# A change to a kernel

A Trainium2 kernel in raw Bass. Each change is traced through the code before it is run; then its result is given, and at the end why.

## The inputs

From the reference program:

~~~python
kernel_name = 'mk_sandwich_d2_jaxref_r8_e1aa6a'
~~~

The reference program's inputs, by name, type and shape:

~~~text
L0_attn_x: float32 [2, 1024, 512]
L0_attn_w_q: float32 [512, 512]
L0_attn_w_k: float32 [512, 512]
L0_attn_w_v: float32 [512, 512]
L0_attn_w_o: float32 [512, 512]
L0_ffn_gate_w: int32 [1376, 512]
L0_ffn_gate_s: float32 [1376, 1]
L0_ffn_up_w: int32 [1376, 512]
L0_ffn_up_s: float32 [1376, 1]
L0_ffn_down_w: int32 [512, 1376]
L0_ffn_down_s: float32 [512, 1]
L1_attn_Wqkv: float32 [512, 544]
L1_attn_Wo: float32 [512, 512]
L1_ffn_W: float32 [512, 512]
L1_ffn_b: float32 [512]
L1_ffn_A: float32 [8, 512, 16]
L1_ffn_B: float32 [8, 16, 512]
L1_ffn_p_scores: float32 [8]
~~~

## The kernel

This version passes the check below. Parts that the changes do not touch are left out, as marked.

~~~python
import itertools
from contextlib import ExitStack
import numpy as np
import concourse.bass as bass
from concourse import mybir
F32 = mybir.dt.float32
F32R = mybir.dt.float32r
BF16 = mybir.dt.bfloat16
I32 = mybir.dt.int32
ALU = mybir.AluOpType
ACT = mybir.ActivationFunctionType
AX = mybir.AxisListType
P = 128
BATCH, SEQ, D = 2, 1024, 512
TOK = BATCH * SEQ
NT = TOK // P
DC = D // P
BLK = 512
NB = TOK // BLK
TB = BLK // P
HEADS, HD = 32, 16
GH = 4
NG = HEADS // GH
ITS = BATCH * NG
HALF = 512
KT = SEQ // P
QT = HALF // P
SCALE = HD ** -0.5
FF = 1376
# ... lines 30 to 32 left out
ER = 128
# ... lines 34 to 37 left out
ALIBI = 4
SHIFT = 2
SIDE = 64
SIDES = P // SIDE
GS = GH // SIDES
LEAD = 3400
ROW_FIXED, STEP_FIXED = 140, 370
LOWEST = -3.0e38
JUNK = 8
# ... lines 47 to 49 left out
        first = kt * P - half * HALF
# ... lines 51 to 57 left out
def split_product(pe, out, left, right, start, stop):
    pe.matmul(out, left[0], right[0], start=start, stop=False)
    pe.matmul(out, left[0], right[1], start=False, stop=False)
    return pe.matmul(out, left[1], right[0], start=False, stop=stop)
class Norm:
    def __init__(self, sb, ps, sems, tag, buffers=2, blocks=2):
# ... lines 64 to 66 left out
        self.low = sb(f"xlT{tag}", [P, buffers, DC, BLK], F32R)
# ... lines 68 to 73 left out
        self.summed, self.meaned, self.padded, self.rooted, self.inverted, self.normed = (
            sems(n) for n in ("ln_stats", "ln_mean", "ln_var_eps", "ln_root", "ln_rstd", "ln_out"))
        self.turned, self.high_out, self.ready = sems("xn_turned"), sems("xhT_ready"), sems("xT_ready")
    def parts(self, nb, c, cols=slice(0, BLK)):
        b = nb % self.buffers
        return self.high[:, b, c, cols], self.low[:, b, c, cols]
def load_block(sp, n, x, nb, free=None):
    if nb:
        sp.wait_ge(n.loaded, 16 * nb)
    if free:
        sp.wait_ge(*free)
    sp.dma_start(n.x[:, nb % n.blocks, :, :], x[BLK * nb:BLK * (nb + 1), :].rearrange("(t p) d -> p t d", p=P)
                 ).then_inc(n.loaded, 16)
# ... lines 87 to 104 left out
def norm_vector(dve, n, nb):
    norm_stats(dve, n, nb)
    norm_apply(dve, n, nb)
def norm_root(act, n, nb):
    act.wait_ge(n.padded, nb + 1)
    act.activation(n.rstd[:, :], n.mv[:, :, 1], ACT.Sqrt).then_inc(n.rooted, 1)
def norm_turn(pe, n, ident, nb, tiles=range(TB)):
    for i in tiles:
# ... lines 113 to 116 left out
        for c in range(DC):
            ins = pe.transpose(n.tp[:, i % 2, c, :], n.xn[:, i, c * P:(c + 1) * P], ident[:, :])
        ins.then_inc(n.turned, 1)
def norm_high(act, n, nb, tiles=range(TB)):
    for i in tiles:
        t = TB * nb + i
        act.wait_ge(n.turned, t + 1)
        act.activation(n.high[:, nb % n.buffers, :, i * P:(i + 1) * P], n.tp[:, i % 2, :, :],
                       ACT.Copy).then_inc(n.high_out, 1)
def norm_low(dve, n, nb, tiles=range(TB)):
    for i in tiles:
        t = TB * nb + i
        dve.wait_ge(n.high_out, t + 1)
        cols = slice(i * P, (i + 1) * P)
# ... lines 131 to 137 stand in the diff
        self.loaded = {k: sems(f"{k}_loaded") for k in aps}
# ... lines 139 to 145 stand in the diff
            sp.dma_start(self.raw[k][:, :, :], ap.rearrange("(c p) e -> p c e", p=P)).then_inc(self.loaded[k], 16)
    def split_high(self, act, keys):
        for k in keys:
            act.wait_ge(self.loaded[k], 16)
            for c in range(self.chunks[k]):
                act.activation(self.high[k][:, c, :], self.raw[k][:, c, :], ACT.Copy).then_inc(self.high_out, 1)
    def split_low(self, dve, keys):
        for k in keys:
            for c in range(self.chunks[k]):
                dve.wait_ge(self.high_out, self.count(k) - self.chunks[k] + c + 1)
                dve.tensor_tensor(self.low[k][:, c, :], self.raw[k][:, c, :], self.high[k][:, c, :].bitcast(F32),
                                  ALU.subtract).then_inc(self.ready, 1)
    def split_piece(self, pool, i):
        k = self.order[0]
        if i == 0:
            pool.wait_ge(self.loaded[k], 16)
        pool.tensor_copy(self.high[k][:, i, :], self.raw[k][:, i, :]).then_inc(self.high_out, 1)
# ... lines 163 to 168 stand in the diff
        return self.high[k][:, c, cols], self.low[k][:, c, cols]
def store_block(sp, r, n, out, nb):
    sp.wait_ge(r.added, TB * (nb + 1))
    if nb:
        sp.wait_ge(r.stored, 16 * nb)
# ... lines 174 to 176 left out
    nb = NB - 1
# ... lines 178 to 183 left out
    def __init__(self, sb, sems, tag, buffers=1):
# ... lines 185 to 189 left out
        self.summed, self.meaned, self.padded, self.rooted, self.inverted, self.normed, self.added = (
            sems(n) for n in ("y_stats", "y_mean", "y_var_eps", "y_root", "y_rstd", "y_normed", "x_added"))
        self.stored = sems("x_stored")
# ... lines 193 to 206 left out
def block_residual_apply(dve, r, nb):
# ... lines 208 to 210 left out
    for i in range(TB):
        dve.tensor_scalar(r.tile(nb, i), r.tile(nb, i), r.mv[:, i, 0:1], r.rstd[:, i:i + 1],
                          ALU.subtract, ALU.mult).then_inc(r.normed, 1)
def block_residual_add(pool, r, n, nb):
    for i in range(TB):
# ... lines 216 to 403 stand in the diff
    def key_width(half, qt):
        return (half * QT + qt + 1) * P if causal else SEQ
    TURNS = 2 * ITS
    UNITS = GH * QT
# ... lines 408 to 410 left out
    units = [(t, qt, h) for t in range(TURNS) for qt in range(QT) for h in by_side]
# ... lines 412 to 415 left out
        ahead = max(done[UNITS * (t + 1) - 1] - rate * max(ends[first_of[t] - 1] - LEAD if t else 0, 0) for t in range(3))
        at = [[] for _ in steps]
        before = []
# ... lines 419 to 422 left out
    before, units_at = plan_units()
    slot_of, slot_before = [], []
    holder, at = {}, 0
# ... lines 426 to 428 left out
        banks = [(at + j) % 4 for j in range(wide)]
# ... lines 430 to 433 left out
    def row_parts(t, qt):
        width = key_width(t % 2, qt)
        return [(a, min(a + HALF, width)) for a in range(0, width, HALF)]
    def step_order(i):
        _, _, _, first, diagonal = steps[i]
# ... lines 439 to 466 left out
    for t in range(TURNS):
        i = max([j for j, ns in enumerate(units_at) if any(units[n][0] == t for n in ns)], default=-1)
# ... lines 469 to 474 stand in the diff
        takes += [("max", t, 0) for t in turn_after.get(i, ())]
    where = {take: n for n, take in enumerate(takes)}
    exps_of = [[where["exp", i, h] for h in range(GH)] for i in range(len(steps))]
    n_loads = 16 * SIDES * (2 * len(Q_PARTS) + (1 if causal else 0))
    n_rows = 16 * SHIFT * SIDES
    def place(t):
        it, half = divmod(t, 2)
        at = slice(SIDE * (it % 2), SIDE * (it % 2) + SIDE)
        cols = slice(SEQ * (it // NG) + HALF * half, SEQ * (it // NG) + HALF * half + HALF)
        return at, it % NG // 2, cols, pair_of(t) % 4
# ... lines 485 to 493 stand in the diff
                    engine.dma_start(kst[dst, buf, :, :].bitcast(F32), kparts(b, it, u)).then_inc(stacks, 16)
                if causal:
                    engine.dma_start(qst[SIDE * u + MAIN:SIDE * u + top, buf, :, :, :].bitcast(F32),
                                     bias_q(it, u)).then_inc(stacks, 16)
        @block.sync
        def _(sp):
            def load_v(it):
                sp.dma_start(vload[:, :, :, :].rearrange("p k h d -> p k (h d)"), vrows(it)).then_inc(v_in, 16)
            def max_rows(t):
# ... lines 503 to 535 left out
            def spread_inverse(t):
                at, _, _, slot = place(t)
# ... lines 538 to 542 left out
            def after_rows(t):
# ... lines 544 to 546 left out
                    fetch(t - 4)
                if 0 <= t - 6 < TURNS:
# ... lines 549 to 570 stand in the diff
                    sp.wait_ge(stacks, n_loads * (it + 2))
                    load_stacks(sp, it + 2)
# ... lines 573 to 578 left out
        def _(pool):
# ... lines 580 to 589 left out
            def divide(t):
                _, chunk, cols, slot = place(t)
                pool.wait_ge(o_moved, 16 * (t + 1))
                pool.wait_ge(i_spread, 16 * (t + 1))
                pool.tensor_tensor(out.on[:, chunk, cols], packed[:, slot, :], inverse[:, slot, :],
                                   ALU.mult).then_inc(divided, 1)
            def after_split(t):
                if t >= 8 and t // 2 % 2:
# ... lines 598 to 607 stand in the diff
            for t in early_turns:
                split_max(t)
# ... lines 610 to 614 left out
                if i - first_of[2 * it] == 1 and it < ITS - 1:
                    spread(it + 1)
# ... lines 617 to 622 stand in the diff
            def take_max(t):
                n = where["max", t, 0]
                act.wait_ge(st_made, n + 1)
                if t:
                    act.wait_ge(m_rows, n_rows * t)
                turned = st_ps[0:UNITS, n % n_st, 0:P]
                act.activation(mparts[:, 0, :], turned, ACT.Copy, scale=-1.0).then_inc(m_high, 1)
                act.activation(mrow[:, :], turned, ACT.Copy, scale=-1.0).then_inc(st_used, 1)
            def exps(i):
                first = steps[i][3]
                order = heads_of(i)
                for h in order:
                    n = where["exp", i, h]
                    act.wait_ge(st_made, n + 1)
                    if h == order[0] and i >= ring:
                        act.wait_ge(pv_done, i - ring + 1)
                    act.activation(probs[:, (i % ring) * GH + h, first:HALF], st_ps[:, n % n_st, first:HALF],
                                   ACT.Exp).then_inc(st_used, 1)
            def copy_o(t):
                act.wait_ge(pv_done, first_of[t + 1])
# ... lines 643 to 651 stand in the diff
                    copy_o(2 * it + half - 1)
                for t in turn_after.get(i, ()):
                    take_max(t)
# ... lines 655 to 658 left out
        def _(dve):
            def maximum(n):
# ... lines 661 to 674 left out
            def copy_o(t):
# ... lines 676 to 678 left out
                dve.tensor_copy(ob[:, t % 3, :], o_ps[:, :]).then_inc(o_out, 1)
            def invert(t):
                dve.wait_ge(s_moved, 16 * (t + 1))
# ... lines 682 to 689 stand in the diff
                if i - 1 == first_of[2 * it + half] and 2 * it + half >= 5:
                    invert(2 * it + half - 5)
                if not causal and kt == 0 and i:
# ... lines 693 to 699 left out
        def _(pe):
            def row_scores(n, part):
# ... lines 702 to 731 left out
            def turn_max(t):
                n = where["max", t, 0]
                pe.wait_ge(maxed, UNITS * (t + 1))
                if n >= n_st:
                    pe.wait_ge(st_used, n - n_st + 1)
                pe.matmul(st_ps[0:UNITS, n % n_st, 0:P], maxes[:, t % 2, :], ident[:, :],
                          start=True, stop=True).then_inc(st_made, 1)
            def values(i):
                it, half, kt, first, _ = steps[i]
# ... lines 741 to 745 left out
                pe.wait_ge(st_used, max(exps_of[i]) + 1)
                for h in range(GH):
# ... lines 748 to 759 stand in the diff
                for kind, *which in step_order(i):
                    if kind == "row":
                        row_scores(*which)
# ... lines 763 to 768 left out
                for t in turn_after.get(i, ()):
                    turn_max(t)
# ... lines 771 to 781 stand in the diff
        self.mv = sb(f"ymv{tag}", [P, 2, 2], F32)
        self.rstd = sb(f"yrstd{tag}", [P, 2], F32)
        self.yn = sb(f"yn{tag}", [P, 2, D], F32)
        self.x_loaded, self.high_out, self.ready, self.made = (sems(n) for n in (
            "x_loaded", "ohT_ready", "oT_ready", "y_made"))
        self.summed, self.meaned, self.padded, self.rooted, self.normed, self.added, self.stored = (sems(n) for n in (
            "y_stats", "y_mean", "y_var_eps", "y_rstd", "y_normed", "x_added", "x_stored"))
    def load(self, sp, nb):
        sp.dma_start(self.xt[:, nb % 2, :, :], self.x[BLK * nb:BLK * (nb + 1), :].rearrange("(t p) d -> p t d", p=P)
                     ).then_inc(self.x_loaded, 16)
    def sync(self, sp):
        for nb in range(NB):
# ... lines 794 to 806 left out
    def store(self, sp, nb):
        sp.dma_start(self.x_out[BLK * nb:BLK * (nb + 1), :].rearrange("(t p) d -> p t d", p=P), self.xt[:, nb % 2, :, :]
                     ).then_inc(self.stored, 16)
# ... lines 810 to 819 left out
    def scalar(self, act, divided, turns):
        for t in range(NT):
            if t % (NT // BATCH) == 0:
                act.wait_ge(divided, turns * (t // (NT // BATCH) + 1))
            if t >= 3:
                act.wait_ge(self.made, t - 2)
            act.activation(self.onh[:, t % 3, :, :], self.on[:, :, t * P:(t + 1) * P], ACT.Copy).then_inc(self.high_out, 1)
    def vector(self, dve, y_ps):
        def low(t):
            dve.wait_ge(self.high_out, t + 1)
            if t >= 3:
                dve.wait_ge(self.made, t - 2)
            dve.tensor_tensor(self.onl[:, t % 3, :, :], self.on[:, :, t * P:(t + 1) * P],
                              self.onh[:, t % 3, :, :].bitcast(F32), ALU.subtract).then_inc(self.ready, 1)
# ... lines 834 to 898 left out
        src = down_w[j0 * P:min(j1 * P, FF), :].rearrange("(j p) d -> p j d", p=k)
# ... lines 900 to 909 left out
    first, second = (0, 1), (2, 3)
# ... lines 911 to 915 left out
        rows, middle, cols = pieces[i][1].shape
# ... lines 917 to 939 left out
        def _(pool):
            for nb in range(NB):
                block_residual_add(pool, r, n, nb)
# ... lines 943 to 979 left out
            def low(which):
                for i in which:
                    dve.wait_ge(w_high, i + 1)
                    dve.tensor_tensor(pieces[i][2], landing(i), pieces[i][1].bitcast(F32),
                                      ALU.subtract).then_inc(w_low, 1)
# ... lines 985 to 1061 left out
def adapter_ffn(nc, sb, ps, sems, tag, x, out, ident, w_ap, b_ap, a_ap, bm_ap, p_ap):
# ... lines 1063 to 1080 left out
    with nc.Block() as block:
# ... lines 1082 to 1094 left out
        def _(pool):
            for nb in range(NB):
                block_residual_add(pool, r, n, nb)
# ... lines 1098 to 1192 left out
        def _(pe):
            norm_turn(pe, n, ident, 0)
            for nb in range(NB):
# ... lines 1196 to 1206 left out
                for i in range(TB):
# ... lines 1208 to 1211 left out
                    for c in range(DC):
                        ins = split_product(pe, z_ps[:, t % 2, :], n.parts(nb, c, cols),
# ... lines 1214 to 1218 left out
                    split_product(pe, m_ps[:, t % 2, :], (uh[:, nb % 2, cols], ul[:, nb % 2, cols]),
                                  w.parts("bm", 0, slice(0, D)), True, True).then_inc(m_made, 1)
                    if i in (1, 2) and nb < NB - 1:
                        norm_turn(pe, n, ident, nb + 1, range(2 * i - 2, 2 * i))
def build(nc, x, w_q, w_k, w_v, w_o, gate_w, gate_s, up_w, up_s, down_w, down_s, wqkv, wo1, w1, b1, a1, bm1,
          p1, ident_in, ramp_in, halves_in, masks_in, power_in, fixed_k, bias_q_in, out):
# ... lines 1225 to 1231 stand in the diff
        turns = [nc.dram_tensor(f"turns{l}", (2 * ITS, GH, 2, HD, HALF), F32, kind="Internal").ap() for l in range(2)]
        inverses = [nc.dram_tensor(f"inverses{l}", (2 * ITS, GH, HALF), F32, kind="Internal").ap() for l in range(2)]
        q_parts = [nc.dram_tensor(f"q_parts{l}", (2, ITS, GH * HD, SEQ), F32, kind="Internal").ap() for l in range(2)]
        k_parts = [nc.dram_tensor("k_parts0", (2, ITS, GH * HD, SEQ), F32, kind="Internal").ap(),
                   nc.dram_tensor("k_parts1", (2, BATCH, HD, SEQ), F32, kind="Internal").ap()]
        bias_copy = nc.dram_tensor("bias_copy", (NG, SIDES, ALIBI, 2, GS * HALF), F32, kind="Internal").ap()
        v_rows = [nc.dram_tensor("v_rows0", (ITS, P, KT, GH * HD), F32, kind="Internal").ap(),
                  nc.dram_tensor("v_rows1", (BATCH, P, KT, HD), F32, kind="Internal").ap()]
        def one(i):
            return slice(i, i + 1) if isinstance(i, int) else bass.ds(i, 1)
# ... lines 1242 to 1257 left out
        def phase():
# ... lines 1259 to 1261 left out
            def sb(name, shape, dt):
                return ctx.enter_context(nc.sbuf_tensor(name, shape, dt))
            def ps(name, shape, dt):
                return ctx.enter_context(nc.psum_tensor(name, shape, dt))
            def sems(name):
                mine.append(nc.alloc_semaphore(f"{name}_{number}"))
                return mine[-1]
# ... lines 1269 to 1272 left out
            return ctx, sb, ps, sems
        out0 = [("split", "q", j * P, 0, P, SCALE, store_parts(q_parts[0], j)) for j in range(DC)]
        out0 += [("split", "k", j * P, 0, P, 1.0, store_parts(k_parts[0], j)) for j in range(DC)]
        out0 += [("v", "v", 0, D, False, store_v0) for _ in range(TB)]
        kv = HEADS * HD + 2 * HD - P
# ... lines 1278 to 1312 stand in the diff
                    gated_ffn(nc, sb, ps, sems, "D", xs[1], xs[2], ident, gate_w, gate_s, up_w, up_s, down_w, down_s)
                else:
                    adapter_ffn(nc, sb, ps, sems, "I", xs[3], xs[4], ident, w1, b1, a1, bm1, p1)
def shape_constants():
# ... lines 1317 to 1319 left out
    def parts(a):
        high = rounded(a)
        return [high, rounded(a.astype(np.float32) - high)]
    later = np.arange(P)[None, :] > np.arange(P)[:, None]
    mask = np.where(later, np.float32(-1e30), np.float32(0))
    ramp = np.zeros((P, SEQ), np.float32)
    ramp[:, SEQ - P:] = mask
    row = np.arange(P) % SIDE
    halves = np.stack([np.eye(P)[SIDE * a + row] for a in range(2)], 1)
    masks = np.stack([mask.T[SIDE * a + row] for a in range(2)], 1)
# ... lines 1330 to 1335 left out
    bias_q = q_rows.reshape(ALIBI, NG, SIDES, GS, 2, HALF).transpose(1, 2, 0, 4, 3, 5)
# ... lines 1337 to 1340 left out
def kernel(**inputs):
# ... lines 1342 to 1360 left out
    for name, v in arrays.items():
        v = np.ascontiguousarray(v)
        in_map[f"in_{name}"] = v
        args.append(nc.dram_tensor(f"in_{name}", v.shape, mybir.dt.from_np(v.dtype), kind="ExternalInput").ap())
    args.append(nc.dram_tensor("out_0", (TOK, D), F32, kind="ExternalOutput").ap())
# ... lines 1366 to 1368 left out
~~~

## The check

Each version is built for the chip and then run in the instruction-level simulator with its race detector on. The run must end, and the outputs must be finite and agree with the reference within bounds. A version can fail by a data race, a semaphore race, a deadlock, NaN or inf, wrong values, a read of memory that it has not written, or a refusal by the build. The simulator fills memory that was never written with NaN and refuses most reads of bytes that still belong to an earlier tile.

## Change 1, to the kernel above

~~~diff
--- before.py
+++ after.py
@@ -131,7 +131,7 @@
         dve.tensor_tensor(n.low[:, nb % n.buffers, :, cols], n.tp[:, i % 2, :, :],
                           n.high[:, nb % n.buffers, :, cols].bitcast(F32), ALU.subtract).then_inc(n.ready, 1)
 class Weights:
-    def __init__(self, sb, sems, tag, aps):
+    def __init__(self, sb, sems, tag, aps, raws=None):
         self.raw, self.high, self.low, self.order = {}, {}, {}, list(aps)
         self.aps = aps
         self.chunks = {k: ap.shape[0] // P for k, ap in aps.items()}
@@ -139,7 +139,7 @@
         self.high_out, self.ready = sems("weights_high"), sems("weights_ready")
         for k, ap in aps.items():
             shape = [P, ap.shape[0] // P, ap.shape[1]]
-            self.raw[k] = sb(f"{k}_raw{tag}", shape, F32)
+            self.raw[k] = (raws or sb)(f"{k}_raw{tag}", shape, F32)
             self.high[k], self.low[k] = (sb(f"{k}_{x}{tag}", shape, F32R) for x in ("high", "low"))
     def load(self, sp):
         for k, ap in self.aps.items():
@@ -163,6 +163,9 @@
         pool.wait_ge(self.high_out, i + 1)
         pool.tensor_tensor(self.low[k][:, i, :], self.raw[k][:, i, :], self.high[k][:, i, :].bitcast(F32),
                            ALU.subtract).then_inc(self.ready, 1)
+    @property
+    def total(self):
+        return self.count(self.order[-1])
     def count(self, k):
         return sum(self.chunks[o] for o in self.order[:self.order.index(k) + 1])
     def parts(self, k, c, cols):
@@ -216,188 +219,190 @@
         pool.wait_ge(r.normed, TB * nb + i + 1)
         x = n.x[:, nb % n.blocks, i, :]
         pool.tensor_tensor(x, x, r.tile(nb, i), ALU.add).then_inc(r.added, 1)
-def project(nc, sb, ps, sems, tag, x, ident, w_aps, outputs, constants=(), copies=()):
-    n_out = len(outputs)
-    splits = [u for u, o in enumerate(outputs) if o[0] == "split"]
-    vs = [u for u, o in enumerate(outputs) if o[0] == "v"]
-    ns, nv = len(splits), len(vs)
-    assert splits == list(range(ns)) and vs
-    n = Norm(sb, ps, sems, tag)
-    parts = sb(f"parts{tag}", [P, ns, 2, BLK], F32R)
-    turned_v = outputs[vs[0]][4]
-    vrows = slice(outputs[vs[0]][2], P)
-    vwide = outputs[vs[0]][3] if turned_v else D
-    vout = sb(f"vout{tag}", [P, TB, vwide // 2 if turned_v else D], F32)
-    vt = sb(f"vt{tag}", [P, BLK], F32) if turned_v else None
-    vt_out = sems("v_rows_ready")
-    w = Weights(sb, sems, tag, w_aps)
-    acc = ps(f"acc_ps{tag}", [P, 6, BLK], F32)
-    made = sems("product_made")
-    hi_out, low_out = sems("part0_ready"), sems("parts_ready")
-    v_out, const_loaded, copied = sems("v_ready"), sems("constants_loaded"), sems("copies_made")
-    stored = [sems(f"stored{i}") for i in range(3)]
-    assert n_out % 3 == 0
-    def stores(u, nb):
-        return stored[u % 3], 16 * (nb * (n_out // 3) + u // 3 + 1)
-    def bank_free(u, nb, first):
-        if u < 6 and first:
-            return None
-        q, b = (u - 6, nb) if u >= 6 else (n_out + u - 6, nb - 1)
-        return (low_out, b * ns + splits.index(q) + 1) if q in splits else (v_out, b * nv + vs.index(q) + 1)
-    with nc.Block() as block:
-        @block.sync
-        def _(sp):
-            load_block(sp, n, x, 0)
-            for dst, src in constants:
-                sp.dma_start(dst, src).then_inc(const_loaded, 16)
-            w.load(sp)
-            load_block(sp, n, x, 1)
-            def store(nb, first):
-                for u, o in enumerate(outputs):
-                    if u in splits:
-                        s = splits.index(u)
-                        sp.wait_ge(low_out, nb * ns + s + 1)
-                        src = parts[o[3]:o[3] + o[4], s, :, :].bitcast(F32)
-                    else:
-                        s = vs.index(u)
-                        sp.wait_ge(v_out, nb * nv + s + 1)
-                        src = vout[:, :, :] if o[4] else vout[:, s, :].rearrange("p (g c) -> p g c", g=NG)
-                    if not (first and u < 3):
-                        sp.wait_ge(*(stores(u - 3, nb) if u >= 3 else stores(n_out + u - 3, nb - 1)))
-                    sp.dma_start(o[-1](nb, s), src).then_inc(stored[u % 3], 16)
-            for nb in range(NB):
-                if nb + 2 < NB:
-                    load_block(sp, n, x, nb + 2, (n.normed, TB * (nb + 1)))
-                store(nb, nb == 0)
-            for u in range(n_out - 3, n_out):
-                sp.wait_ge(*stores(u, NB - 1))
-        @block.vector
-        def _(dve):
-            def lows(nb, which):
-                for s in which:
-                    u = splits[s]
-                    o = outputs[u]
-                    rows = slice(o[3], o[3] + o[4])
-                    dve.wait_ge(hi_out, nb * ns + s + 1)
-                    dve.scalar_tensor_tensor(out=parts[rows, s, 1, :], in0=acc[rows, u % 6, :], scalar=o[5],
-                                             in1=parts[rows, s, 0, :].bitcast(F32), op0=ALU.mult, op1=ALU.subtract
-                                             ).then_inc(low_out, 1)
-            norm_vector(dve, n, 0)
-            w.split_low(dve, w.order[:1])
-            norm_low(dve, n, 0)
-            w.split_low(dve, w.order[1:])
-            for nb in range(NB):
-                if nb < NB - 1:
-                    norm_vector(dve, n, nb + 1)
-                lows(nb, range(0, 4))
-                if nb < NB - 1:
-                    norm_low(dve, n, nb + 1)
-                lows(nb, range(4, ns))
-        @block.gpsimd
-        def _(pool):
-            for dst, src in copies:
-                pool.dma_start(dst, src).then_inc(copied, 16)
-            if copies:
-                pool.wait_ge(copied, 16 * len(copies))
-        @block.scalar
-        def _(act):
-            def copies(nb, us, first):
-                for u in us:
-                    o = outputs[u]
-                    act.wait_ge(made, nb * n_out + u + 1)
-                    if not first:
-                        act.wait_ge(*stores(u, nb - 1))
-                    if turned_v and u == 0:
-                        if not first:
-                            act.wait_ge(made, nb * n_out)
-                        act.activation(vt[vrows, :], acc[vrows, u % 6, :], ACT.Copy).then_inc(vt_out, 1)
-                    if u in splits:
-                        rows = slice(o[3], o[3] + o[4])
-                        act.activation(parts[rows, splits.index(u), 0, :], acc[rows, u % 6, :], ACT.Copy,
-                                       scale=o[5]).then_inc(hi_out, 1)
-                    elif o[4]:
-                        act.activation(vout[:, :, :], acc[:, u % 6, 0:TB * vwide].rearrange(
-                            "p (t c) -> p t c", t=TB)[:, :, vwide // 2:], ACT.Copy).then_inc(v_out, 1)
-                    else:
-                        act.activation(vout[:, vs.index(u), :], acc[:, u % 6, :], ACT.Copy).then_inc(v_out, 1)
-            norm_root(act, n, 0)
-            w.split_high(act, w.order[:1])
-            norm_high(act, n, 0)
-            w.split_high(act, w.order[1:])
-            for nb in range(NB):
-                if nb < NB - 1:
-                    norm_root(act, n, nb + 1)
-                copies(nb, range(0, 4), nb == 0)
-                if nb < NB - 1:
-                    norm_high(act, n, nb + 1)
-                copies(nb, range(4, n_out), nb == 0)
-        @block.tensor
-        def _(pe):
-            def products(nb, us, first):
-                for u in us:
-                    o = outputs[u]
-                    if first:
-                        pe.wait_ge(w.ready, w.count(o[1]))
-                    old = bank_free(u, nb, first)
-                    if old:
-                        pe.wait_ge(*old)
-                    bank = acc[:, u % 6, :]
-                    if turned_v and u == 0 and not first:
-                        pe.wait_ge(vt_out, nb)
-                    if o[4] and u in vs:
-                        pe.wait_ge(vt_out, nb + 1)
-                        for t in range(TB):
-                            ins = pe.transpose(bank[:, t * vwide:(t + 1) * vwide], vt[vrows, t * P:(t + 1) * P],
-                                               ident[vrows, vrows])
-                    elif u in splits:
-                        for c in range(DC):
-                            ins = split_product(pe, bank, w.parts(o[1], c, slice(o[2], o[2] + P)), n.parts(nb, c),
-                                                c == 0, c == DC - 1)
-                    else:
-                        t = vs.index(u)
-                        for c in range(DC):
-                            ins = split_product(pe, bank, n.parts(nb, c, slice(t * P, (t + 1) * P)),
-                                                w.parts(o[1], c, slice(o[2], o[2] + o[3])), c == 0, c == DC - 1)
-                    ins.then_inc(made, 1)
-            if constants:
-                pe.wait_ge(const_loaded, 16 * len(constants))
-            norm_turn(pe, n, ident, 0)
-            for nb in range(NB):
-                pe.wait_ge(n.ready, TB * (nb + 1))
-                products(nb, range(0, 4), nb == 0)
-                if nb < NB - 1:
-                    norm_turn(pe, n, ident, nb + 1)
-                products(nb, range(4, n_out), nb == 0)
-def attention(nc, sb, ps, sems, tag, causal, qparts, kparts, vrows, out, turns, inverses, ident, ramp, halves, masks, fixed_k, bias_q):
+class Project:
+    LAST = 3
+    def __init__(self, weights, early, late, sems, tag, banks, raws, x, ident, w_aps, outputs):
+        self.x, self.ident, self.outputs, self.banks = x, ident, outputs, banks
+        self.n_out = len(outputs)
+        self.splits = [u for u, o in enumerate(outputs) if o[0] == "split"]
+        self.vs = [u for u, o in enumerate(outputs) if o[0] == "v"]
+        self.ns, self.nv = len(self.splits), len(self.vs)
+        assert self.splits == list(range(self.ns)) and self.vs and self.n_out % 3 == 0
+        self.n = Norm(early, lambda *_: banks[:, 0:2, :].rearrange("p b (c q) -> p b c q", c=DC), sems, tag)
+        self.parts = late(f"parts{tag}", [P, self.ns, 2, BLK], F32R)
+        first_v = outputs[self.vs[0]]
+        self.turned_v = first_v[4]
+        self.vrows = slice(first_v[2], P)
+        self.vwide = first_v[3] if self.turned_v else D
+        self.vout = late(f"vout{tag}", [P, TB, self.vwide // 2 if self.turned_v else D], F32)
+        self.vt = late(f"vt{tag}", [P, BLK], F32) if self.turned_v else None
+        self.w = Weights(weights, sems, tag, w_aps, raws)
+        self.made, self.vt_out = sems("product_made"), sems("v_rows_ready")
+        self.hi_out, self.low_out, self.v_out = sems("part0_ready"), sems("parts_ready"), sems("v_ready")
+        self.stored = [sems(f"stored{i}") for i in range(3)]
+    def stores(self, u, nb):
+        return self.stored[u % 3], 16 * (nb * (self.n_out // 3) + u // 3 + 1)
+    def stored_block(self, engine, nb):
+        for u in range(self.n_out - 3, self.n_out):
+            engine.wait_ge(*self.stores(u, nb))
+    def bank(self, u, nb):
+        return 2 + u % 6 if nb < NB - 1 else 8 - self.LAST + u % self.LAST
+    def taken(self, u, nb):
+        if u in self.splits:
+            return self.low_out, nb * self.ns + self.splits.index(u) + 1
+        return self.v_out, nb * self.nv + self.vs.index(u) + 1
+    def bank_free(self, u, nb):
+        ring = 6 if nb < NB - 1 else self.LAST
+        if u >= ring:
+            return self.taken(u - ring, nb)
+        return self.taken(self.n_out + u - ring, nb - 1) if nb else None
+    def others_left(self, pe):
+        pe.wait_ge(self.n.ready, TB * NB)
+        for u in range(self.n_out - 6, self.n_out - self.LAST):
+            pe.wait_ge(*self.taken(u, NB - 2))
+    def last_left(self, pe):
+        for u in range(self.n_out - self.LAST, self.n_out):
+            pe.wait_ge(*self.taken(u, NB - 1))
+    def store(self, sp, nb, u):
+        o = self.outputs[u]
+        sp.wait_ge(*self.taken(u, nb))
+        if u in self.splits:
+            s = self.splits.index(u)
+            src = self.parts[o[3]:o[3] + o[4], s, :, :].bitcast(F32)
+        else:
+            s = self.vs.index(u)
+            src = self.vout[:, :, :] if o[4] else self.vout[:, s, :].rearrange("p (g c) -> p g c", g=NG)
+        if nb or u >= 3:
+            sp.wait_ge(*(self.stores(u - 3, nb) if u >= 3 else self.stores(self.n_out + u - 3, nb - 1)))
+        sp.dma_start(o[-1](nb, s), src).then_inc(self.stored[u % 3], 16)
+    def copy(self, act, nb, u):
+        o, bank = self.outputs[u], self.banks[:, self.bank(u, nb), :]
+        act.wait_ge(self.made, nb * self.n_out + u + 1)
+        if nb:
+            act.wait_ge(*self.stores(u, nb - 1))
+        if self.turned_v and u == 0:
+            if nb:
+                act.wait_ge(self.made, nb * self.n_out)
+            act.activation(self.vt[self.vrows, :], bank[self.vrows, :], ACT.Copy).then_inc(self.vt_out, 1)
+        if u in self.splits:
+            rows = slice(o[3], o[3] + o[4])
+            act.activation(self.parts[rows, self.splits.index(u), 0, :], bank[rows, :], ACT.Copy,
+                           scale=o[5]).then_inc(self.hi_out, 1)
+        elif o[4]:
+            act.activation(self.vout[:, :, :], bank[:, 0:TB * self.vwide].rearrange(
+                "p (t c) -> p t c", t=TB)[:, :, self.vwide // 2:], ACT.Copy).then_inc(self.v_out, 1)
+        else:
+            act.activation(self.vout[:, self.vs.index(u), :], bank[:, :], ACT.Copy).then_inc(self.v_out, 1)
+    def low(self, dve, nb, s):
+        u = self.splits[s]
+        o = self.outputs[u]
+        rows = slice(o[3], o[3] + o[4])
+        dve.wait_ge(self.hi_out, nb * self.ns + s + 1)
+        dve.scalar_tensor_tensor(out=self.parts[rows, s, 1, :], in0=self.banks[rows, self.bank(u, nb), :], scalar=o[5],
+                                 in1=self.parts[rows, s, 0, :].bitcast(F32), op0=ALU.mult, op1=ALU.subtract
+                                 ).then_inc(self.low_out, 1)
+    def product(self, pe, nb, u):
+        o, bank, n, w = self.outputs[u], self.banks[:, self.bank(u, nb), :], self.n, self.w
+        if nb == 0:
+            pe.wait_ge(w.ready, w.count(o[1]))
+        old = self.bank_free(u, nb)
+        if old:
+            pe.wait_ge(*old)
+        if self.turned_v and u == 0 and nb:
+            pe.wait_ge(self.vt_out, nb)
+        if o[4] and u in self.vs:
+            pe.wait_ge(self.vt_out, nb + 1)
+            for t in range(TB):
+                ins = pe.transpose(bank[:, t * self.vwide:(t + 1) * self.vwide], self.vt[self.vrows, t * P:(t + 1) * P],
+                                   self.ident[self.vrows, self.vrows])
+        elif u in self.splits:
+            for c in range(DC):
+                ins = split_product(pe, bank, w.parts(o[1], c, slice(o[2], o[2] + P)), n.parts(nb, c),
+                                    c == 0, c == DC - 1)
+        else:
+            t = self.vs.index(u)
+            for c in range(DC):
+                ins = split_product(pe, bank, n.parts(nb, c, slice(t * P, (t + 1) * P)),
+                                    w.parts(o[1], c, slice(o[2], o[2] + o[3])), c == 0, c == DC - 1)
+        ins.then_inc(self.made, 1)
+    def sync(self, sp, load_more):
+        load_block(sp, self.n, self.x, 0)
+        self.w.load(sp)
+        load_block(sp, self.n, self.x, 1)
+        for nb in range(NB - 1):
+            if nb + 2 < NB:
+                load_block(sp, self.n, self.x, nb + 2, (self.n.normed, TB * (nb + 1)))
+            if nb == NB // BATCH:
+                self.stored_block(sp, nb - 1)
+                load_more()
+            for u in range(self.n_out):
+                self.store(sp, nb, u)
+    def scalar(self, act):
+        n, w = self.n, self.w
+        norm_root(act, n, 0)
+        w.split_high(act, w.order[:1])
+        norm_high(act, n, 0)
+        w.split_high(act, w.order[1:])
+        for nb in range(NB - 1):
+            norm_root(act, n, nb + 1)
+            for u in range(0, 4):
+                self.copy(act, nb, u)
+            norm_high(act, n, nb + 1)
+            for u in range(4, self.n_out):
+                self.copy(act, nb, u)
+    def vector(self, dve):
+        n, w = self.n, self.w
+        norm_vector(dve, n, 0)
+        w.split_low(dve, w.order[:1])
+        norm_low(dve, n, 0)
+        w.split_low(dve, w.order[1:])
+        for nb in range(NB - 1):
+            norm_vector(dve, n, nb + 1)
+            for s in range(0, 4):
+                self.low(dve, nb, s)
+            norm_low(dve, n, nb + 1)
+            for s in range(4, self.ns):
+                self.low(dve, nb, s)
+    def tensor(self, pe):
+        n = self.n
+        norm_turn(pe, n, self.ident, 0)
+        for nb in range(NB - 1):
+            pe.wait_ge(n.ready, TB * (nb + 1))
+            for u in range(0, 4):
+                self.product(pe, nb, u)
+            norm_turn(pe, n, self.ident, nb + 1)
+            for u in range(4, self.n_out):
+                self.product(pe, nb, u)
+def attention(nc, fixed_sb, step_sb, turn_sb, sems, tag, banks, causal, proj, qparts, kparts, vrows, out, turns,
+              inverses, ident, ramp, halves, masks, fixed_k, bias_q, constants, copies):
     bias_rows = ALIBI if causal else 0
     top = MAIN + bias_rows
     rows = top + SHIFT
     kh = 1 if causal else GS
     vh = 1 if causal else GH
     ring, n_st = 3, 3
-    qst = sb(f"q_stack{tag}", [P, 3, 2, GS, HALF], F32R)
-    kst = sb(f"k_stack{tag}", [P, 3, kh, SEQ], F32R)
-    vload = sb(f"v_load{tag}", [P, KT, vh, HD], F32)
-    vone = sb(f"v_ones{tag}", [P, 2, KT, vh, 2 * HD], F32)
-    probs = sb(f"probs{tag}", [P, ring * GH, HALF], F32)
-    maxes = sb(f"maxes{tag}", [P, 2, GH * QT], F32)
-    junk = sb(f"junk{tag}", [P, JUNK, SEQ], BF16) if causal else None
-    mrow = sb(f"mrow{tag}", [GH * QT, P], F32)
-    mparts = sb(f"mparts{tag}", [GH * QT, SHIFT, P], F32R)
-    s_ps = ps(f"s_ps{tag}", [P, 4, HALF], F32)
-    st_ps = ps(f"st_ps{tag}", [P, n_st, HALF], F32)
-    o_ps = ps(f"o_ps{tag}", [P, HALF], F32)
-    ob = sb(f"o_copy{tag}", [P, 3, HALF], F32)
-    packed = sb(f"o_packed{tag}", [P, 4, HALF], F32)
-    inverse = sb(f"o_inverse{tag}", [P, 4, HALF], F32)
-    few = sb(f"o_sums{tag}", [P, 2, GH * HALF // P], F32)
-    fewer = sb(f"o_recip{tag}", [P, 2, GH * HALF // P], F32)
+    qst = fixed_sb(f"q_stack{tag}", [P, 3, 2, GS, HALF], F32R)
+    kst = fixed_sb(f"k_stack{tag}", [P, 3, kh, SEQ], F32R)
+    vload = fixed_sb(f"v_load{tag}", [P, KT, vh, HD], F32)
+    vone = fixed_sb(f"v_ones{tag}", [P, 2, KT, vh, 2 * HD], F32)
+    probs = step_sb(f"probs{tag}", [P, ring * GH, HALF], F32)
+    maxes = fixed_sb(f"maxes{tag}", [P, 2, GH * QT], F32)
+    junk = fixed_sb(f"junk{tag}", [P, JUNK, SEQ], BF16) if causal else None
+    mrow = fixed_sb(f"mrow{tag}", [GH * QT, P], F32)
+    mparts = fixed_sb(f"mparts{tag}", [GH * QT, SHIFT, P], F32R)
+    s_ps, st_ps, o_ps = banks[:, 0:4, :], banks[:, 4:4 + n_st, :], banks[:, 7, :]
+    ob = turn_sb(f"o_copy{tag}", [P, 3, HALF], F32)
+    packed = turn_sb(f"o_packed{tag}", [P, 4, HALF], F32)
+    inverse = turn_sb(f"o_inverse{tag}", [P, 4, HALF], F32)
+    few = turn_sb(f"o_sums{tag}", [P, 2, GH * HALF // P], F32)
+    fewer = turn_sb(f"o_recip{tag}", [P, 2, GH * HALF // P], F32)
     o_stored, o_moved, s_moved, inverted = (sems(k) for k in ("o_stored", "o_moved", "sums_moved", "sums_inverted"))
     i_stored, i_spread, divided = sems("inverses_stored"), sems("inverses_spread"), sems("o_divided")
     stacks, v_in, v_set, fixed = sems("stacks_loaded"), sems("v_loaded"), sems("v_spread"), sems("fixed_rows")
     scored, maxed = sems("row_scores_ready"), sems("row_max_ready")
     st_made, st_used = sems("key_scores_ready"), sems("key_scores_used")
     m_high, m_parts, m_rows = sems("max_high"), sems("max_parts_ready"), sems("max_rows_ready")
+    const_loaded, copied = sems("constants_loaded"), sems("copies_made")
     pv_done, o_out = sems("probs_used"), sems("o_copied")
     def side(h):
         return SIDE * (h // GS)
@@ -469,6 +474,16 @@
         if i >= 0:
             turn_after[i + 1] = turn_after.get(i + 1, []) + [t]
     early_turns = [t for t in range(TURNS) if not any(t in ts for ts in turn_after.values())]
+    def plan_ahead():
+        order, given = [], 0
+        for j, n in enumerate(before):
+            order.append(("unit", n))
+            order += [("turn", t) for t in early_turns if j == min(UNITS * (t + 1) + 1, len(before) - 1)]
+            due = proj.n_out * (j + 1) // len(before)
+            order += [("out", u) for u in range(given, due)]
+            given = due
+        return order
+    ahead = plan_ahead()
     takes = [("max", t, 0) for t in early_turns]
     for i in range(len(steps)):
         takes += [("exp", i, h) for h in heads_of(i)]
@@ -485,9 +500,9 @@
     def pair_of(t):
         return 2 * (t // 4) + t % 2
     with nc.Block() as block:
-        def load_stacks(engine, it, sides=range(SIDES)):
+        def load_stacks(engine, it):
             buf = it % 3
-            for u in sides:
+            for u in range(SIDES):
                 for r, (a, b) in enumerate(zip(Q_PARTS, K_PARTS)):
                     dst = slice(SIDE * u + HD * r, SIDE * u + HD * r + HD)
                     engine.dma_start(qst[dst, buf, :, :, :].bitcast(F32), qparts(a, it, u)).then_inc(stacks, 16)
@@ -549,22 +564,37 @@
                     store_inverse(t - 6)
                 if 0 <= t - 7 < TURNS:
                     spread_inverse(t - 7)
-            load_stacks(sp, 0, range(0, 1))
-            load_v(0)
+            def load_more():
+                sp.wait_ge(proj.w.ready, proj.w.total)
+                load_stacks(sp, 0)
+                load_v(0)
+            for dst, src in constants:
+                sp.dma_start(dst, src).then_inc(const_loaded, 16)
+            proj.sync(sp, load_more)
+            for kind, n in ahead:
+                if kind == "out":
+                    proj.store(sp, NB - 1, n)
+                elif kind == "turn":
+                    max_rows(n)
+                    after_rows(n)
             sp.wait_ge(stacks, n_loads)
             load_stacks(sp, 1)
+            proj.stored_block(sp, NB - 1)
             out.w.load(sp)
             out.load(sp, 0)
             sp.wait_ge(out.x_loaded, 16)
             out.load(sp, 1)
             for it in range(ITS):
-                max_rows(2 * it)
+                if 2 * it not in early_turns:
+                    max_rows(2 * it)
                 if it < ITS - 1:
                     sp.wait_ge(v_set, it + 2)
                     load_v(it + 1)
-                after_rows(2 * it)
-                max_rows(2 * it + 1)
-                after_rows(2 * it + 1)
+                if 2 * it not in early_turns:
+                    after_rows(2 * it)
+                if 2 * it + 1 not in early_turns:
+                    max_rows(2 * it + 1)
+                    after_rows(2 * it + 1)
                 if it:
                     sp.wait_ge(st_made, max(exps_of[first_of[2 * it] - 1]) + 1)
                 if it < ITS - 2:
@@ -598,10 +628,14 @@
                     divide(t - 8)
                 if 3 <= t < 3 + out.w.count("wo"):
                     out.w.split_piece(pool, t - 3)
+            for dst, src in copies:
+                pool.dma_start(dst, src).then_inc(copied, 16)
             for u in range(SIDES):
                 pool.dma_start(kst[SIDE * u + MAIN:SIDE * u + rows, :, :, :].rearrange("r b h t -> r (b h) t"), fixed_k[
                     ALIBI - bias_rows:, :].rearrange("r (b t) -> r b t", b=1).broadcast_to(
                     [rows - MAIN, 3 * kh, SEQ])).then_inc(fixed, 16)
+            if copies:
+                pool.wait_ge(copied, 16 * len(copies))
             pool.memset(vone[:, :, :, :, :], 1.0).then_inc(v_set, 1)
             pool.wait_ge(v_set, 1)
             spread(0)
@@ -617,6 +651,7 @@
             for t in range(TURNS - 8, TURNS):
                 if t // 2 % 2:
                     divide(t)
+            pool.wait_ge(const_loaded, 16 * len(constants))
             out.gpsimd(pool)
         @block.scalar
         def _(act):
@@ -643,9 +678,12 @@
                 if t >= 3:
                     act.wait_ge(o_stored, 16 * (t - 2))
                 act.activation(ob[:, t % 3, :], o_ps[:, :], ACT.Copy).then_inc(o_out, 1)
-            load_stacks(act, 0, range(1, SIDES))
-            for t in early_turns:
-                take_max(t)
+            proj.scalar(act)
+            for kind, n in ahead:
+                if kind == "out":
+                    proj.copy(act, NB - 1, n)
+                elif kind == "turn":
+                    take_max(n)
             for i, (it, half, kt, *_) in enumerate(steps):
                 exps(i)
                 if causal and kt == 0 and i:
@@ -682,8 +720,17 @@
                 if t >= 2:
                     dve.wait_ge(i_stored, 16 * (t - 1))
                 dve.reciprocal(fewer[:, t % 2, :], few[:, t % 2, :]).then_inc(inverted, 1)
-            for n in before:
-                maximum(n)
+            proj.vector(dve)
+            dve.wait_ge(const_loaded, 16 * len(constants))
+            lows = 0
+            for kind, n in ahead:
+                if kind == "unit":
+                    maximum(n)
+                elif kind == "out" and 0 < n <= proj.ns:
+                    proj.low(dve, NB - 1, lows)
+                    lows += 1
+            for s in range(lows, proj.ns):
+                proj.low(dve, NB - 1, s)
             for i, (it, half, kt, *_) in enumerate(steps):
                 for n in units_at[i]:
                     maximum(n)
@@ -748,12 +795,19 @@
                     ins = pe.matmul(o_ps[32 * h:32 * h + 32, first:HALF], vone[:, it % 2, kt, h % vh, :],
                                     probs[:, (i % ring) * GH + h, first:HALF], start=kt == 0, stop=i + 1 == first_of[t + 1])
                 ins.then_inc(pv_done, 1)
+            pe.wait_ge(const_loaded, 16 * len(constants))
+            proj.tensor(pe)
             pe.wait_ge(fixed, 16 * SIDES)
-            for n in before:
-                for part in range(len(row_parts(*units[n][:2]))):
-                    row_scores(n, part)
-            for t in early_turns:
-                turn_max(t)
+            proj.others_left(pe)
+            for kind, n in ahead:
+                if kind == "unit":
+                    for part in range(len(row_parts(*units[n][:2]))):
+                        row_scores(n, part)
+                elif kind == "turn":
+                    turn_max(n)
+                else:
+                    proj.product(pe, NB - 1, n)
+            proj.last_left(pe)
             for i, (it, half, kt, *_) in enumerate(steps):
                 if kt == 0:
                     pe.wait_ge(m_rows, n_rows * (2 * it + half + 1))
@@ -771,11 +825,11 @@
             values(len(steps) - 1)
             out.tensor(pe, s_ps)
 class Output:
-    def __init__(self, sb, sems, tag, x, x_out, wo_ap, power):
+    def __init__(self, sb, load_sb, sems, tag, x, x_out, wo_ap, power):
         self.x, self.x_out, self.power = x, x_out, power
         self.on = sb(f"on{tag}", [P, DC, TOK], F32)
-        self.w = Weights(sb, sems, tag, {"wo": wo_ap})
-        self.xt = sb(f"xt{tag}", [P, 2, TB, D], F32)
+        self.w = Weights(load_sb, sems, tag, {"wo": wo_ap})
+        self.xt = load_sb(f"xt{tag}", [P, 2, TB, D], F32)
         self.onh = sb(f"onhT{tag}", [P, 3, DC, P], F32R)
         self.onl = sb(f"onlT{tag}", [P, 3, DC, P], F32R)
         self.stats = sb(f"ystats{tag}", [P, 2, 6], F32)
@@ -1225,7 +1279,6 @@
     with ExitStack() as whole:
         xs = [x] + [nc.dram_tensor(f"x{k}", (TOK, D), F32, kind="Internal").ap() for k in range(1, 4)] + [out]
         ident = whole.enter_context(nc.sbuf_tensor("ident", [P, P], F32))
-        ramp = whole.enter_context(nc.sbuf_tensor("ramp", [P, SEQ], F32))
         halves = whole.enter_context(nc.sbuf_tensor("halves", [P, 2, P], BF16))
         masks = whole.enter_context(nc.sbuf_tensor("masks", [P, 2, P], BF16))
         power = whole.enter_context(nc.sbuf_tensor("power", [P, 1], F32))
@@ -1278,35 +1331,50 @@
         out1 = [("split", "qkv", kv, P - 2 * HD, HD, 1.0, store_k1)]
         out1 += [("split", "qkv", j * P, 0, P, SCALE, store_parts(q_parts[1], j)) for j in range(DC)]
         out1 += [("v", "qkv", P - 2 * HD, 2 * HD, True, store_v1)]
-        consts = [(ident[:, :], ident_in), (ramp[:, :], ramp_in), (halves[:, :, :], halves_in),
-                  (masks[:, :, :], masks_in), (power[:, :], power_in)]
         copied = [(bias_copy.rearrange("g u r f t -> (g u r f) t"), bias_q_in)]
+        def memory(at):
+            def sb(name, shape, dt):
+                t = nc.alloc_sbuf_tensor_at(name, shape, dt, offset=sb.end)
+                sb.end += -(-int(np.prod(shape[1:])) * (2 if dt == BF16 else 4) // 32) * 32
+                return t
+            sb.end = at
+            return sb
         for layer in range(2):
+            tag = "BG"[layer]
+            def heads_q(c, it, u):
+                v = q_parts[layer].rearrange("c i (u j d) (f t) -> c i u d f j t", u=SIDES, d=HD, f=2)
+                return v[c, it, u]
+            def heads_k(c, it, u):
+                if layer:
+                    return k_parts[1][c, one(it // NG)].rearrange("b d (j t) -> (b d) j t", j=1)
+                v = k_parts[0].rearrange("c i (u j d) t -> c i u d j t", u=SIDES, d=HD)
+                return v[c, one(it), u].rearrange("i d j t -> (i d) j t")
+            def v_of(it):
+                return v_rows[layer][one(it // NG if layer else it)].rearrange("i p k c -> (i p) k c")
+            def bias_q(it, u):
+                return bias_copy[it % NG, u].rearrange("r f (j t) -> r f j t", j=GS)
             ctx, sb, ps, sems = phase()
             with ctx:
-                if layer == 0:
-                    project(nc, sb, ps, sems, "A", xs[0], ident, {"q": w_q, "k": w_k, "v": w_v}, out0, consts, copied)
-                else:
-                    project(nc, sb, ps, sems, "F", xs[2], ident, {"qkv": wqkv}, out1)
-            with ExitStack() as kept:
-                tag = "BG"[layer]
-                def heads_q(c, it, u):
-                    v = q_parts[layer].rearrange("c i (u j d) (f t) -> c i u d f j t", u=SIDES, d=HD, f=2)
-                    return v[c, it, u]
-                def heads_k(c, it, u):
-                    if layer:
-                        return k_parts[1][c, one(it // NG)].rearrange("b d (j t) -> (b d) j t", j=1)
-                    v = k_parts[0].rearrange("c i (u j d) t -> c i u d j t", u=SIDES, d=HD)
-                    return v[c, one(it), u].rearrange("i d j t -> (i d) j t")
-                def v_of(it):
-                    return v_rows[layer][one(it // NG if layer else it)].rearrange("i p k c -> (i p) k c")
-                def bias_q(it, u):
-                    return bias_copy[it % NG, u].rearrange("r f (j t) -> r f j t", j=GS)
-                ctx, sb, ps, sems = phase()
-                with ctx:
-                    out_stage = Output(sb, sems, "CH"[layer], xs[2 * layer], xs[2 * layer + 1], (w_o, wo1)[layer], power)
-                    attention(nc, sb, ps, sems, tag, layer == 1, heads_q, heads_k, v_of, out_stage, turns[layer],
-                              inverses[layer], ident, ramp, halves, masks, fixed_k, bias_q)
+                def named(letter):
+                    return lambda name: sems(f"{name}_{letter}")
+                base = -(-nc.sbuf_base // 32) * 32
+                banks = ps(f"banks{tag}", [P, 8, HALF], F32)
+                weights_at, late_at, early_at, fixed_at = (base + k for k in (0, 49408, 90368, 147968))
+                assert fixed_at + 61600 <= nc.sbuf_usable_end
+                fixed_sb = memory(fixed_at)
+                raws, steps_sb = memory(fixed_at), memory(early_at)
+                turn_sb = memory(early_at + 3 * GH * HALF * 4)
+                weights = ({"q": w_q, "k": w_k, "v": w_v}, {"qkv": wqkv})[layer]
+                proj = Project(memory(weights_at), memory(early_at), memory(late_at), named("AF"[layer]), "AF"[layer], banks, raws,
+                               xs[2 * layer], ident, weights, (out0, out1)[layer])
+                out_stage = Output(memory(weights_at), memory(late_at), named("CH"[layer]), "CH"[layer], xs[2 * layer],
+                                   xs[2 * layer + 1], (w_o, wo1)[layer], power)
+                ramp = nc.alloc_sbuf_tensor_at(f"ramp{tag}", [P, SEQ], F32, offset=nc.sbuf_usable_end // 32 * 32 - 4 * SEQ) if layer else None
+                consts = [(ramp[:, :], ramp_in)] if layer else [(ident[:, :], ident_in), (halves[:, :, :], halves_in),
+                                                                (masks[:, :, :], masks_in), (power[:, :], power_in)]
+                attention(nc, fixed_sb, steps_sb, turn_sb, sems, tag, banks, layer == 1, proj, heads_q, heads_k, v_of,
+                          out_stage, turns[layer], inverses[layer], ident, ramp, halves, masks, fixed_k, bias_q, consts,
+                          () if layer else copied)
             ctx, sb, ps, sems = phase()
             with ctx:
                 if layer == 0:
~~~

### Trace

1. Hunks in order.
 - `Weights`: optional `raws` allocator and a `total` property.
 - `project` becomes class `Project`. Blocks 0..NB-2 run as before; block 3 is left to the caller. Accumulators move to banks 2..7, and to 5..7 for block 3; `tp` takes banks 0..1.
 - `attention`: `s_ps` takes banks 0..3, `st_ps` 4..6, `o_ps` 7, all slices of `banks`. SBUF comes from three allocators.
 - `plan_ahead` interleaves units, early turns and block 3's outputs.
 - `load_stacks` is issued by SP only. New semaphores: `const_loaded`, `copied`.
 - `Output` takes a second allocator. `ramp` becomes layer 1's own tensor. `build` places everything at fixed offsets.

2. Fixed area against the weight landings. `raws` and `fixed_sb` both start at `fixed_at`. `qst` is 3·2·2·512·4 = 24576 bytes. Layer 0's raws are three of 4·512·4 = 8192, so 24576: exactly `qst`. Layer 1's single raw is 4·544·4 = 8704. Does Pool's early `fixed_k` DMA into `kst`, or the `vone` memset, hit a landing? Both lie past byte 24576, so no. `qst` is first written in `load_more`, after `sp.wait_ge(proj.w.ready, proj.w.total)`. The last increment follows DVE's last raw read, and DVE waited for the high copies. Closed.

3. End of the fixed area. Layer 0: 24576 + 24576 + 2048 + 8192 + 128 + 512 + 1024 = 61056. Layer 1: 24576 + 12288 + 512 + 2048 + 128 + 16384 + 512 + 1024 = 57472. The assert leaves 61600 bytes, and `ramp` takes the last 4096, so it starts at or beyond `fixed_at` + 57504 - 32 before alignment; both addresses are 32-multiples, so at least 57504. No overlap. As offsets, 147968 + 61600 = 209568 bytes; ident, halves and masks add 512 each plus `power`, about 211136 against about 208 KiB.

4. Weight area, 49408 bytes. Projection: layer 0 high and low 6·8192 = 49152. Output: `on` 32768, `onh` and `onl` 12288, yn 4096, small ones 128: 49280. Both fit. `on` is written by `divide` after `o_moved`, which follows `values` on PE, after every projection matmul.

5. Late area, 90368 - 49408 = 40960. Layer 0: parts 32768 + vout 8192 = 40960. Output: three 8192 weights and xt 16384 = 40960. Exact. `out.w.load` follows `proj.stored_block(sp, NB - 1)`, and each store follows `taken`, so the DVE and ACT accesses are complete. Layer 1's `vt` is read by PE transposes, before `made`, `v_out` and that store. Closed.

6. Early area, 57600. Norm: x 16384, xn 8192, high and low 16384 each, 57344, with 256 left for statistics. Probs 24576 plus turn buffers 6144 + 8192 + 8192 + 256 = 47360. Can the turn buffers be written while block 3's products read high/low? The first, `ob`, is written only after `pv_done`, which follows probs; `exps(0)` waits on `st_made` from key scores issued after `proj.last_left(pe)`; PE matmuls complete in program order, as the Trainium skill states for TensorE. Closed.

7. PSUM, block 3. `n_out` is 12 or 6. Block 2 uses bank `2 + u % 6`; u = n_out-6, -5, -4 sit in 2, 3, 4, and u = n_out-3..n_out-1 in 5, 6, 7. `others_left` waits for the first three, and for all `n.ready`, which frees the `tp` banks 0 and 1. `bank_free(0, 3)` is `taken(n_out - 3, 2)`, bank 5, the bank it will write. For u = 3 the owner is u = 0. Correct. The bank-level collision rule of the Trainium skill's PSUM page is met.

8. Early turns write `st_ps[.., n % 3]`: turn 0 goes to bank 4, free after `others_left`. A second early turn would go to bank 5, in use by block 3. Can turn 1 be early? It needs all 32 units in `before`. The planner's cost lines are left out, so the count cannot be formed exactly. The printed formula subtracts `rate` times the time beyond `LEAD`. With roughly 370 ns per step plus four exps, causal turn 0 takes about 5.7 us against 3.4 us, leaving some units of turn 1 for the steps. Full turns leave more. One early turn is the likely plan, but this is an estimate. The same estimate keeps turn 2's units out of `before`, so `load_stacks(sp, 1)` after `ahead` does not block them.

9. Deadlock in `ahead`. PE at out u needs `taken(u - 3)`. DVE performs low s at the position of out s+1, so low u-3 stands before out u. Low s needs ACT copy s, which needs product s and block 2's stores, all issued by `sync`. V outputs are taken by ACT alone. At a turn, PE waits `maxed` 16, reached by position 15 or later; `min(UNITS*(t+1)+1, len(before)-1)` is not before that. ACT then copies, Pool splits and SP moves rows. Pool reaches `split_max` after `spread(0)`, fed by `load_v(0)` in `load_more`. No cycle. DVE counts: n = 1..8 gives eight lows in layer 0, n = 1..5 five in layer 1.

10. DRAM order. At nb = 2, `stored_block(sp, 1)` waits for all three store chains of tokens 0..1023, which is batch 0; stacks and V for it = 0 read only that. Items 8 and later load after `stored_block(NB - 1)`. `bias_copy` is awaited in layer 0 by Pool before its block ends, and read in layer 1.

11. Constants. PE waits `const_loaded` before `norm_turn` uses `ident`; DVE waits before `maximum` uses `ramp`; Pool waits before `out.gpsimd`. All wait the full total, as the Trainium skill's DMA page requires. `stacks` now counts from SP alone, with `wait_ge(stacks, n_loads)` before the next load, so no partial fill can be shared.

12. Layer 1's turned V: ACT copies `vt` at u = 0 only after `made` reaches `nb * n_out`, so the prior transposes have finished; PE rewrites that bank after `vt_out` and `low_out`. Closed.

13. Forecast: no certain fault. The riskiest access is the early `turn_max` into bank 4 beside block 3's products, closed by `others_left` provided only one turn is early. The fixed offsets fit to the byte. A pass is expected; the remaining risk is a PSUM conflict from a second early turn.

Verdict before the run: it passes the check (chance of passing: 77 in 100).

### Result

The version passed the check.

## Why change 1 passed

A near version failed with a semaphore race:

~~~text
SemaphoreRace: PE (I-20513) waits for semaphore $152 max_rows_ready_3 >= 128, which can be met by SP (I-14881) (incremented it to 80), SP (I-14882) (incremented it to 96), SP (I-14884) (incremented it to 112), SP (I-14885) (incremented it to 128) and also by SP (I-14915) (incremented it to 144), SP (I-14916) (incremented it to 160), SP (I-14918) (incremented it to 176), SP (I-14919) (incremented it to 192): on hardware the wait may pass after either.
~~~

From that version to this one:

~~~diff
--- before.py
+++ after.py
@@ -593,6 +593,7 @@
                 if 2 * it not in early_turns:
                     after_rows(2 * it)
-                max_rows(2 * it + 1)
-                after_rows(2 * it + 1)
+                if 2 * it + 1 not in early_turns:
+                    max_rows(2 * it + 1)
+                    after_rows(2 * it + 1)
                 if it:
                     sp.wait_ge(st_made, max(exps_of[first_of[2 * it] - 1]) + 1)
~~~

With `n_rows` = 16·2·2 = 64, `max_rows(t)` must add exactly 64 per turn, because PE waits for `n_rows * (2 * it + half + 1)`, which is 128 for turn 1. The new `ahead` loop on SP already issues `max_rows(n)` and `after_rows(n)` for every early turn. The later `for it` loop must therefore skip those turns. It does so with `if 2 * it not in early_turns` and `if 2 * it + 1 not in early_turns`.

The near version lacks only the second guard. The two versions can differ only if an odd turn is early, so its failure shows that one is; the wait for 128 points to turn 1. Four SP increments take `max_rows_ready_3` from 64 to 128. SP then takes it on to 192. This is the repeat of turn 1: everything SP issues up to the end of `ahead` is the same in the version that passed, and the repeat is the first `max_rows` after it. No printed line makes SP wait there for PE to pass 128, or for the increments up to 128 to land. The checker's message shows the race: either set of increments can meet the wait, because the later set is ordered neither after the wait nor after the increments that the wait counted.

With turn 1 early, `turn_max` also writes bank 5, one of block 3's three. The printed protection is the position in `plan_ahead` plus the `maxed` wait, which follows DVE's earlier lows. The length of `before` is not printed, so only the run confirms that this suffices.

The trace in hindsight. The forecast was right, but its reasons missed the deciding guard: no step tested SP issuing an early turn's rows twice. Step 8 is false at "One early turn is the likely plan": the near version's failure requires an odd early turn, and its wait for 128 fits turn 1. The step's estimate that units of turn 1 are left for the steps in both layers is false with it, for the layer that raced. Step 13's closing condition, "provided only one turn is early", falls with it; `others_left` does not free bank 5 from block 3's outputs. Step 8 rested on a guess about left-out planner lines. The byte sums in steps 2 to 6 recount correctly. The pass settles the open PSUM doubt for the simulated runs only; nothing was run on a chip.

To carry over. When some loop trips are moved into an earlier interleaved loop, check on every engine that the old loop skips exactly those trips, even and odd, by counting each semaphore's increments per trip against its waits.
